# A change to a kernel

A Trainium2 kernel in Tile. Each change is traced through the code before it is run; then its result is given, and at the end why.

## The inputs

From the reference program:

~~~python
kernel_name = 'mk_cond_resid_d1_seqx_r2_c37050'
_drawn_inputs = setup_inputs
def setup_inputs(seed: int=0):
    np.random.seed(seed)
    _w = jnp.asarray
    def _rec_inputs():
        import jax
        import jax.numpy as jnp
        _rk = jax.random.key(seed)
        x = 7.22e-05 + 1 * jax.random.normal(jax.random.fold_in(_rk, 1), (8, 512, 1024), jnp.float32)
        _lenS = 512 - jax.random.randint(jax.random.fold_in(_rk, 7), (8,), 0, max(1, 512 // 4) + 1, jnp.int32)
        _lenS2 = 512 - jax.random.randint(jax.random.fold_in(_rk, 8), (8,), 0, max(1, 512 // 4) + 1, jnp.int32)
        cond_2048 = jax.random.bernoulli(jax.random.fold_in(_rk, 11), 0.5063, (8, 1024)).astype(jnp.float32)
        return (x, cond_2048)
    x, cond_2048 = _rec_inputs()
    def _L0_cond_setup():
        import jax, jax.numpy as jnp
        import numpy as np
        NH = 8
        NEG = -1e+30
        key = jax.random.key(seed)
        k1, k2, k3, k4 = jax.random.split(key, 4)
        B, D, T = (4, 512, 1024)
        x = jax.random.normal(k1, (B, D, T), dtype=jnp.float32)
        mask = jax.random.randint(k2, (B, T), 0, 2).astype(jnp.float32)
        lim = float(np.sqrt(6.0 / (D + D)))
        Wq = jax.random.uniform(k3, (D, D), dtype=jnp.float32, minval=-lim, maxval=lim)
        Wo = jax.random.uniform(k4, (D, D), dtype=jnp.float32, minval=-lim, maxval=lim)
        return {'x': x, 'mask': mask, 'Wq': Wq, 'Wo': Wo}
    _L0_cond_all = _L0_cond_setup()
    _L0_cond_in = {k: v for k, v in _L0_cond_all.items() if k in ('Wq', 'Wo')}
    del _L0_cond_all
    return {'x': x, 'cond_2048': cond_2048, 'L0_cond_Wq': _L0_cond_in['Wq'], 'L0_cond_Wo': _L0_cond_in['Wo']}
def setup_inputs(seed=0):
    import zlib
    import numpy as np
    out = dict(_drawn_inputs(seed))
    spreads = {}
    factors = {}
    for name, (base, spread) in spreads.items():
        noise = np.random.default_rng([zlib.crc32(name.encode()), seed]).standard_normal(out[name].shape)
        drawn = base * np.exp(spread * noise) if base else spread * noise
        out[name] = jnp.asarray(drawn.astype(out[name].dtype))
    for name, factor in factors.items():
        out[name] = (out[name] * factor).astype(out[name].dtype)
    return out
~~~

## The kernel

This version passes the check below. Parts that the changes do not touch are left out, as marked.

~~~python
import math
from collections import defaultdict, deque
from contextlib import ExitStack
import concourse.bass as bass
import concourse.tile as tile
from concourse import mybir
from concourse.masks import make_identity
from concourse._compat import with_exitstack
F32 = mybir.dt.float32
I32 = mybir.dt.int32
AF = mybir.ActivationFunctionType
ALU = mybir.AluOpType
# ... lines 13 to 18 left out
Q = 32
SHORT = 536
LONG = 576
TINY = 1e-26
@with_exitstack
def attention_of_all_tokens(ctx, tc, x, mask, out, ident, wqT, woT):
    nc = tc.nc
    B, D, T = x.shape
    P = 128
    DK = D // NH
    SCALE = 1.0 / math.sqrt(DK)
    ND = D // P
    NT = T // P
# ... lines 32 to 34 left out
    A = P // Q
    sb = ctx.enter_context(tc.tile_pool(name="gsb", bufs=2))
# ... lines 37 to 63 left out
    def prep_tasks(b, pr):
# ... lines 65 to 89 left out
        def values():
# ... lines 91 to 99 left out
        if (b, pr) not in vds:
# ... lines 101 to 108 left out
    es, rs, sums, ris, tes, rbs, cTs, avs = {}, {}, {}, {}, {}, {}, {}, {}
    def scores(u):
        b, pr, h, c = u
# ... lines 112 to 134 left out
        es[u] = e
    def turn(u):
        b, pr, h, c = u
# ... lines 138 to 144 left out
        b, pr, h = head
        nm = "%d_%d_%d" % head
        ri = ris.pop(head)
        pt = bank(f"pr_{nm}")
# ... lines 149 to 159 left out
    def attend(head, part):
        b, pr, h = head
        nm = "%d_%d_%d" % head
# ... lines 163 to 166 left out
        for g in range(part * A // 2, (part + 1) * A // 2):
            for t in range(NT):
                m = t % 2
                for a in range(A):
                    nc.tensor.matmul(
                        av[a][m * DK : (m + 1) * DK, 0 : NT * Q],
                        v4[a * Q : (a + 1) * Q, :, A * t + g],
                        r[a * Q : (a + 1) * Q, A * t + g, :, :].rearrange("p c j -> p (c j)"),
# ... lines 175 to 179 left out
        rows = slice(h * DK, (h + 1) * DK)
        if h == 0:
            tes[b, pr] = [
                sb.tile([P, NT, A, Q], F32, tag=f"te{m}", name=f"te{m}_{nm}", bufs=1)
                for m in range(2)
            ]
            cTs[b, pr] = [
# ... lines 187 to 189 left out
        for a in range(A):
            for m in range(2):
                nc.scalar.copy(
                    te[m][rows, :, a, :],
                    av[a][m * DK : (m + 1) * DK, 0 : NT * Q].rearrange("p (c j) -> p c j", j=Q),
# ... lines 195 to 197 left out
        for n in range(NN):
            cols = slice(n * NB, (n + 1) * NB)
            nc.gpsimd.tensor_tensor(
                flat[0][rows, cols], flat[0][rows, cols], flat[1][rows, cols], ALU.add
            )
            nc.gpsimd.tensor_tensor(
                cTs[b, pr][n][rows, :], flat[0][rows, cols], rbs[b, pr][rows, cols], ALU.mult
            )
        if h == 1 and pr == ND - 1:
            outs.extend(lambda ec=ec, n=n: output(b, ec, n) for n in range(NN) for ec in range(ND))
    def output(b, ec, n):
        nm = f"{b}_{ec}_{n}"
        cols = slice(n * NB, (n + 1) * NB)
        xr = sb.tile([P, NB], F32, tag="xr", name=f"xr_{nm}")
        nc.sync.dma_start(xr, x[b, ec * P : (ec + 1) * P, cols])
        po = bank(f"po_{nm}")
        for dc in range(ND):
            nc.tensor.matmul(
                po,
                woT[:, dc, ec * P : (ec + 1) * P],
                cTs[b, dc][n],
                start=(dc == 0),
                stop=(dc == ND - 1),
            )
        o = sb.tile([P, NB], F32, tag="o", name=f"o_{nm}")
        nc.scalar.copy(o, po)
        nc.gpsimd.tensor_tensor(o, o, xr, ALU.add)
        nc.scalar.dma_start(out[b, ec * P : (ec + 1) * P, cols], o)
    order = [(b, pr) for b in range(B) for pr in range(ND)]
    heads = [(b, pr, h) for b, pr in order for h in range(2)]
    preps, outs = deque(), deque()
    with tc.manual_schedule():
# ... lines 230 to 235 left out
        last = None
        for i in range(len(heads) + 1):
            head = heads[i] if i < len(heads) else None
            before = heads[i - 1] if i else None
            if head:
# ... lines 241 to 245 left out
                elif pr == ND - 2 and b + 1 < B:
                    load_batch(b + 1)
                    load_mask(b + 1)
            for s in range(NT // 2):
                for c in (2 * s, 2 * s + 1):
                    if head:
                        scores((*head, c))
                    if last:
                        turn(last)
                        if last[3] == NT - 1:
                            invert(last[:3])
                    last = (*head, c) if head else None
# ... lines 258 to 270 left out
def attention_of_kept_tokens(ctx, tc, x, mask, wq, wo, out, ident, wqT, woT, verdict, flag):
    nc = tc.nc
    B, D, T = x.shape
    P = 128
    DK = D // NH
    SCALE = 1.0 / math.sqrt(DK)
    ND = D // P
    NT = T // P
    NB = 512
    NN = T // NB
    A = P // Q
    K = D // Q
    NQ = 4
    TA = T // A
    NC = -(-LONG // P)
    LAST = NC - 1
    LP = LAST * P
    W = NC * P
# ... lines 289 to 300 stand in the diff
    ps = ctx.enter_context(tc.tile_pool(name="fps", bufs=2, space=PSUM))
    dr = ctx.enter_context(tc.tile_pool(name="fdr", bufs=2, space=DRAM))
    keep = ctx.enter_context(tc.tile_pool(name="keep", bufs=1))
    within = keep.tile([P, Q], F32, name="within")
    share_of_one = keep.tile([P, 1], F32, name="share_of_one")
    key = keep.tile([P, NC], F32, name="key")
    kept = keep.tile([P, B], F32, name="kept")
    origin = keep.tile([P, NT], I32, name="origin")
    block_origin = keep.tile([P, B, NT], I32, name="block_origin")
    pads = keep.tile([P, B, NC], F32, name="pads")
    pens = keep.tile([P, B, NC], F32, name="pens")
    blanks = keep.tile([P, B, NC], F32, name="blanks")
    low = keep.tile([P, 2, LAST], F32, name="low")
    lowest = keep.tile([P, DK], F32, name="lowest")
    sums = [keep.tile([P, 2, NC], F32, name=f"sums_{i}") for i in range(2)]
    ris = [keep.tile([P, Q], F32, name=f"ris_{i}") for i in range(2)]
    homes = [keep.tile([B * NT, P], F32, name=f"home_{i}") for i in range(2)]
# ... lines 318 to 320 left out
    rows_of_x = [dr.tile([T + 1, D], F32, name=f"xd_{b}", bufs=1) for b in range(B)]
    def banks(name, tag="t"):
        return ps.tile([P, 2, NB], F32, tag=tag, name=name, bufs=2 if tag == "s" else 1)
    def flip(to, block, r):
        nc.tensor.matmul(to, block, ident[heads[r], heads[r]], start=True, stop=True)
    behind = mybir.DependencyInfo(mybir.DependencyClass.Sync, mybir.DependencyReason.DATA)
    reads = {}
    def follow(mm, read):
        if read:
            tc.add_manual_dep(mm.ins, read, behind, reason="other row tiles' banks")
# ... lines 331 to 343 left out
    def load_piece(b, i, queue=None):
        half, a = divmod(i, A)
        if i == 0:
            xs[b] = sb.tile([P, K, TA], F32, tag="x", name=f"x_{b}", bufs=2)
        ks = slice(half * K // 2, (half + 1) * K // 2)
        (queue or nc.sync).dma_start(
            xs[b][a * Q : (a + 1) * Q, ks, :], by_quarters(x[b])[a][:, ks, :]
        )
    def load_natural(b, r, to):
        features = x[b].rearrange("(d p) t -> d p t", d=ND)
        for d in range(ND):
            nc.sync.dma_start(to[:, d, :], features[d][:, r * NB : (r + 1) * NB])
    def turn_first(i, pt, x0):
        r, at = divmod(i * P, NB)
# ... lines 358 to 361 left out
        tag = "oc" if i < 3 else "xin"
        xt = sb.tile([P, D], F32, tag=tag, name=f"xt_0_{i}", bufs=3 if i < 3 else NC)
        nc.scalar.copy(xt, pt[:, i % 2, :])
        nc.gpsimd.dma_start(rows_of_x[0][i * P : (i + 1) * P, :], xt)
    def turn(b, i):
        n = NT // NQ
        xt = sb.tile([P, n, D], F32, tag="xt", name=f"xt_{b}_{i}", bufs=2)
        nc.vector.transpose(
            xt.rearrange("p i (k f) -> p i k f", f=Q),
# ... lines 371 to 377 left out
    def add_features(b, i):
        if i == 0:
            xbars[b] = sb.tile([P, K], F32, tag="xbar", name=f"xbar_{b}")
        ks = slice(i * K // NQ, (i + 1) * K // NQ)
        nc.vector.tensor_reduce(xbars[b][:, ks], xs[b][:, ks, :], axis=AX.X, op=ALU.add)
    def place_ranks(b):
        rank = sb.tile([P, T], F32, tag="rank", name=f"rank_{b}", bufs=1)
        found = sb.tile([P, NC], F32, tag="found", name=f"found_{b}")
        if b:
            source = sb.tile([P, NC], I32, tag="source", name=f"source_{b}")
        else:
            source = keep.tile([P, NC], I32, name="source_0")
# ... lines 390 to 396 left out
    def search(b, i):
        rank, found, source = searches[b]
        junk = sb.tile([P, T], F32, tag="junk", name=f"junk_{b}_{i}", bufs=1)
        col = slice(i, i + 1)
        n = T - i * P
        nc.vector.tensor_scalar(
            junk[:, :n], rank[:, i * P :], key[:, col], 0.0, ALU.is_le, ALU.add, accum_out=found[:, col]
        )
        nc.vector.tensor_scalar(source[:, col], found[:, col], float(i * P), None, ALU.add)
    def gather(b, i):
# ... lines 407 to 409 left out
        xin = sb.tile([P, D], F32, tag="xin", name=f"xin_{b}_{i}", bufs=NC)
# ... lines 411 to 417 left out
    def place_columns(b):
        if b not in xcs:
            xcs[b] = sb.tile([P, ND, NK + 1], F32, tag="xc", name=f"xc_{b}", bufs=2)
        return xcs[b]
    def collect(b, i, pt, at=256):
        n = sizes[i]
        xin, xc = xins[b][i], place_columns(b)
        for d in range(ND):
            for r in range(n // DK):
                for c in range(2):
                    flip(
                        pt[heads[c], r, at + d * DK : at + (d + 1) * DK],
                        xin[heads[r], d * P + c * DK : d * P + (c + 1) * DK],
                        r,
                    )
        def end(copy=nc.vector.tensor_copy):
            if i < LAST:
                copy(
# ... lines 436 to 453 left out
    def put_mean(b, pt, wide):
        xc = place_columns(b)
        at = 384
# ... lines 457 to 466 left out
        def end():
            half = sb.tile([P, ND], F32, tag="half", name=f"half_{b}")
# ... lines 469 to 481 left out
    def project(pair, sweep, read=None):
        b, pr = pair
# ... lines 484 to 503 left out
        copy = nc.scalar.copy(qT[:, :NK].rearrange("p (s k) -> p s k", s=2), pq[:, :, :KH])
# ... lines 505 to 507 left out
        b, pr = pair
# ... lines 509 to 538 left out
    def turn_last_values(pair, pt):
# ... lines 540 to 543 left out
        def end():
            copy = nc.vector.tensor_copy(
# ... lines 546 to 567 left out
        b, pr = pair
# ... lines 569 to 581 left out
        b, pr = pair
# ... lines 583 to 588 left out
    es, rbs, cTs, avs, begun = {}, {}, {}, {}, set()
    def scores(pair, c):
        qT, nm = qTs[pair], "%d_%d_%d" % (*pair, c)
        acc = sums[pair[1] % 2]
        if c < LAST:
            e = sb.tile([P, 2, 2, KH], F32, tag="e", name=f"e_{nm}", bufs=4)
            s = [banks(f"s_{nm}_{h}", "s") for h in range(2)]
            for hf in range(2):
                for h in range(2):
                    for r in range(2):
                        to = slice(r * DK, (r + 1) * DK)
                        at = c * P + r * DK
                        nc.tensor.matmul(
                            s[h][to, hf, :KH],
                            qT[heads[h], at : at + DK],
                            qT[heads[h], hf * KH : (hf + 1) * KH],
# ... lines 605 to 607 left out
            of = [t[:, :, :KH] for t in s]
        else:
            e = sb.tile([P, 2, KH], F32, tag="el", name=f"el_{nm}")
            s = banks(f"s_{nm}", "s")
            for h in range(2):
                for hf in range(2):
                    to = slice(hf * DK, (hf + 1) * DK)
                    nc.tensor.matmul(
                        s[to, h, :KH],
                        qT[heads[h], LP : LP + DK],
                        qT[heads[h], hf * KH : (hf + 1) * KH],
# ... lines 619 to 621 left out
            of = [s[:, h, :KH] for h in range(2)]
        for h in range(2):
# ... lines 624 to 631 left out
            if h == 0:
                reads["scores"] = act.ins.name
        es[pair, c] = e
    def weigh(pair, c, cross, read=None):
        v, e = vs[pair], es[pair, c]
        first = (pair, c) not in begun
        begun.add((pair, c))
        if c == 0 and first:
            avs[pair] = banks("av_%d_%d" % pair, "av")
        for r in range(2):
            rows = slice(r * DK, (r + 1) * DK)
            hf = r ^ cross
            for h in range(2):
                mm = nc.tensor.matmul(
                    avs[pair][heads[h], hf, :KH],
                    v[rows, c, heads[h]],
                    e[rows, h, hf, :] if c < LAST else e[rows, h, :],
                    start=(c == 0 and first),
                    stop=(c == LAST),
                )
                if r == h == 0:
                    follow(mm, read and reads[read])
    def weigh_behind(pair, before, c, read):
        cross = c in (2, 4)
        if c == 0:
            if before:
                weigh(before, LAST - 1, cross, read)
                weigh(before, LAST, cross)
        elif c == 1:
            weigh(pair, 0, cross)
        else:
            weigh(pair, c - 2, cross, read)
            weigh(pair, c - 1, cross)
    def place_contexts(pair):
        cTs[pair] = sb.tile([P, NK], F32, tag="cT", name="cT_%d_%d" % pair, bufs=2 * ND)
        return cTs[pair]
    def by_halves(t):
        return t[:, :NK].rearrange("p (s k) -> p s k", s=2)
    def end_values(pair):
        copy = nc.scalar.copy(by_halves(place_contexts(pair)), avs.pop(pair)[:, :, :KH])
        reads["contexts"] = copy.ins.name
    def end_values_last(pair):
        cT, av = place_contexts(pair), avs.pop(pair)
        for hf in range(2):
            cols = slice(hf * KH, (hf + 1) * KH)
            nc.vector.tensor_tensor(cT[:, cols], av[:, hf, :KH], rbs[pair][:, cols], ALU.mult)
        nc.vector.tensor_copy(cT[:, NK - 1 : NK], qms.pop(pair))
    def spread(pair, inv):
        rb = rbs[pair] = sb.tile([P, W], F32, tag="rb", name="rb_%d_%d" % pair)
        pt = banks("rb_%d" % pair[1])
        for i in range(NC):
            g, at = divmod(i, LAST)
            for h in range(2):
                nc.tensor.matmul(
                    pt[heads[h], g, at * P : (at + 1) * P],
# ... lines 687 to 691 left out
        nc.scalar.copy(rb[:, LP:], pt[:, 1, :P])
        nc.scalar.copy(rb[:, :LP], pt[:, 0, :])
    def inverses(pair):
        b, pr = pair
        acc, ri = sums[pr % 2], ris[pr % 2]
        nc.vector.tensor_tensor(
            acc, acc, shares.pop(pair).unsqueeze(1).to_broadcast([P, 2, NC]), ALU.add
# ... lines 699 to 701 left out
        inv = ri[:, : 2 * NC].rearrange("p (h c) -> p h c", h=2)
# ... lines 703 to 706 left out
    def invert(pair):
        b, pr = pair
        inverses(pair)
        rt = sb.tile([P, Q], F32, tag="rt", name=f"rt_{b}_{pr}")
        nc.vector.transpose(rt, ris[pr % 2])
        row = rows[pair] = dr.tile([2, NC, A, Q], F32, tag="row", name=f"row_{b}_{pr}")
        for a in range(A):
            nc.sync.dma_start(
                row[:, :, a, :].rearrange("h c j -> (h c) j"), rt[a * Q : a * Q + 2 * NC, :]
            )
    def load_inverses(pair):
        row = rows.pop(pair)
        rb = sb.tile([P, W], F32, tag="rb", name="rb_%d_%d" % pair)
        for h in range(2):
            nc.sync.dma_start(
                rb[h * DK : (h + 1) * DK, :],
                row[h].rearrange("c a j -> (c a j)").partition_broadcast(DK),
            )
        rbs[pair] = rb
    def sum_last(pair):
        rb = rbs[pair]
        end = rb[:, LP : LP + DK]
        nc.vector.tensor_tensor(end, end, rb[:, LP + DK : W], ALU.add)
        nc.vector.tensor_tensor(lowest, lowest, end, ALU.min)
        nc.vector.tensor_scalar(end, end, TINY, None, ALU.max)
        nc.vector.reciprocal(end, end)
    def contexts(pair):
        sum_last(pair)
        cT, rb = cTs[pair], rbs.pop(pair)
        nc.vector.tensor_tensor(cT, cT, rb[:, :NK], ALU.mult)
        nc.vector.tensor_copy(cT[:, NK - 1 : NK], qms.pop(pair))
    ods, gs, wholes, pos = {}, {}, {}, {}
    def place_outputs(b):
# ... lines 740 to 823 stand in the diff
        store_result(b, i, oc, nc.sync)
    def load_rows(b, i):
        g = sb.tile([P, D], F32, tag="g", name=f"g_{b}_{i}", bufs=NT)
        nc.sync.dma_start(g, by_tokens(rows_of_x[b][:T, :])[:, i, :])
        gs[b, i] = g
    def finish_blocks(b, i):
        if i == 0:
            wholes[b] = sb.tile([P, K, TA], F32, tag="x", name=f"whole_{b}", bufs=2)
        nc.vector.transpose(
            in_blocks(wholes[b], b)[:, i],
            gs.pop((b, i)).rearrange("p (k f) -> p k f", f=Q),
        )
    def store_whole(b, i, queue=None):
        half, a = divmod(i, A)
        ks = slice(half * K // 2, (half + 1) * K // 2)
        (queue or nc.sync).dma_start(
            by_quarters(out[b])[a][:, ks, :], wholes[b][a * Q : (a + 1) * Q, ks, :]
        )
    def fetch_last(b):
        for i in range(NT):
            tag, bufs = ("xin", NC) if i < NC else ("g", NT)
            g = sb.tile([P, D], F32, tag=tag, name=f"g_{b}_{i}", bufs=bufs)
            most = min(NK, END + (i + 1) * P)
# ... lines 847 to 853 left out
    def fetch(b, i):
        nc.gpsimd.indirect_dma_start(
# ... lines 856 to 859 left out
            compute_op=ALU.add,
        )
    residual = []
    def load_residual(r):
        t = sb.tile([P, ND, NK + 1], F32, tag="xc", name=f"residual_{r}", bufs=2)
        load_natural(B - 1, r, t[:, :, :NB])
        residual.append(t)
    def finish_tokens(b, i):
        r, at = divmod(i * P, NB)
        xr = residual[r][:, :, at : at + P]
        pt = banks(f"o_{b}_{i}", ("t", "av")[i % 2])
# ... lines 871 to 873 left out
        nc.vector.tensor_tensor(xr, o, xr, ALU.add)
# ... lines 875 to 883 left out
    def load_weights(w, nm, queue=None):
        weights[nm] = []
        for e in range(ND):
            t = sb.tile([P, D], F32, tag="g", name=f"{nm}_{e}", bufs=NT)
            (queue or nc.sync).dma_start(t, w[e * P : (e + 1) * P, :])
            weights[nm].append(t)
    def turn_weights(nm, d, pt):
        to = pt[:, d % 2, :]
        for e in range(ND):
            nc.tensor.transpose(
                to[:, e * P : (e + 1) * P], weights[nm][e][:, d * P : (d + 1) * P], ident
            )
        nc.scalar.copy(wqT[:, d, :], to)
    def turn_outputs(d):
        pt = banks(f"wo_t{d}")
        for e in range(ND):
            for r in range(2):
                for c in range(2):
                    at = d * P + c * DK
                    flip(
                        pt[heads[c], r, e * DK : (e + 1) * DK],
                        weights["wo"][e][heads[r], at : at + DK],
                        r,
                    )
        nc.scalar.copy(
            woT[:, d, :].rearrange("p (e r m) -> p r e m", e=ND, r=2),
            pt[:, :, :E].rearrange("p r (e m) -> p r e m", e=ND),
        )
    def early():
        BC = B * NT
# ... lines 914 to 932 left out
        before = keep.tile([BC, B, NT], F32, name="before")
# ... lines 934 to 943 left out
        nc.gpsimd.iota(
            key, pattern=[[P, NC]], base=0, channel_multiplier=1, allow_small_or_imprecise_dtypes=True
# ... lines 946 to 948 left out
        nc.vector.tensor_reduce(
            within, ident.rearrange("p (a f) -> p f a", a=A), axis=AX.X, op=ALU.add
        )
        seen["zero"] = keep.tile([1, D], F32, name="zero")
# ... lines 953 to 958 left out
        nc.vector.tensor_reduce(totals[:, 0:1], mrow, axis=AX.X, op=ALU.add)
        nc.vector.tensor_tensor(odd, mrow, mrow, ALU.mult)
        nc.vector.tensor_tensor(odd, odd, mrow, ALU.not_equal)
        nc.vector.tensor_reduce(totals[:, 1:2], odd, axis=AX.X, op=ALU.add)
        nc.vector.tensor_copy(spread, totals.unsqueeze(2).to_broadcast([BC, 2, P]))
        pt = banks("mcol_t")
        pr = pt[:, 1, :]
        nc.tensor.transpose(pt[:, 0, :BC], mrow, ident[:BC, :BC])
        mcol = keep.tile([P, BC], F32, name="mcol")
        nc.scalar.copy(mcol, pt[:, 0, :BC])
# ... lines 969 to 972 left out
        pk = banks("kept_t", "av")[:, 0, :]
        nc.tensor.matmul(pk[:, 0:B], spread[:, 0, :], same, start=True, stop=True)
        nc.tensor.matmul(pk[:, B : B + 1], spread[:, 1, :], ones[:BC, 0:1], start=True, stop=True)
        rank = keep.tile([BC, P], F32, name="rank_row")
        nc.scalar.copy(rank, pr[:BC, :P])
# ... lines 978 to 982 left out
        pt = banks("rank_t", "s")
# ... lines 984 to 992 left out
        nc.scalar.copy(searches[0][0].rearrange("p (r n) -> p r n", r=NN), pt)
        pt = None
        for i in range(NT):
            if i % 2 == 0:
                pt = banks(f"xt_0_{i}", ("s", "t", "av", "s")[i // 2])
            turn_first(i, pt, x0)
        nc.vector.tensor_scalar(key[DK:P, LAST:NC], key[DK:P, LAST:NC], float(-DK), None, ALU.add)
        nc.vector.tensor_reduce(most[:, 0:1], kept, axis=AX.X, op=ALU.max)
        nc.vector.tensor_tensor(most[:, 0:1], most[:, 0:1], most[:, 1:2], ALU.add)
# ... lines 1002 to 1005 left out
        for i in range(NC):
            search(0, i)
# ... lines 1008 to 1019 left out
        nc.vector.tensor_reduce(xbar, x0, axis=AX.X, op=ALU.add)
        for d in range(ND):
            if d % 2 == 0:
                pt = banks(f"wq_t{d}", ("t", "av")[d // 2])
            turn_weights("wq", d, pt)
    def count_blanks():
        for c in range(LAST):
            nc.vector.tensor_scalar(blanks[:, :, c], kept, -1.0, float(NK), ALU.mult, ALU.add)
        nc.vector.tensor_scalar(
            blanks[:DK, :, LAST], kept[:DK, :], -1.0, float(KH), ALU.mult, ALU.add
        )
        nc.vector.tensor_scalar(blanks[:DK, :, LAST], blanks[:DK, :, LAST], 0.0, None, ALU.max)
        nc.vector.tensor_scalar(
            blanks[DK:P, :, LAST], kept[DK:P, :], -1.0, float(NK), ALU.mult, ALU.add
        )
        nc.vector.tensor_scalar(
            blanks[DK:P, :, LAST], blanks[DK:P, :, LAST], float(KH), None, ALU.min
        )
    def rank_rows():
        BC = B * NT
        rowed = seen["rowed"]
        total = sb.tile([BC, 1], F32, tag="total", name="row_totals", bufs=1)
        nc.vector.tensor_reduce(total, rowed, axis=AX.X, op=ALU.add)
        wide = sb.tile([BC, P], F32, tag="junk", name="row_spread", bufs=1)
        nc.vector.tensor_copy(wide, total.to_broadcast([BC, P]))
        pt = banks("row_t", "av")
        nc.tensor.transpose(pt[:, 0, :BC], rowed, ident[:BC, :BC])
        turned = sb.tile([P, BC], F32, tag="turned", name="row_turned", bufs=1)
        nc.vector.tensor_copy(turned, pt[:, 0, :BC])
        nc.tensor.matmul(pt[:BC, 1, :P], turned, seen["upto"], start=True, stop=False)
# ... lines 1050 to 1056 left out
        rank = seen["rank"] = sb.tile([BC, P], F32, tag="rank_rows", name="rank_rows", bufs=1)
        nc.vector.tensor_copy(rank, pt[:BC, 1, :P])
        nc.sync.dma_start(ranks, rank)
    def place_all():
        mrow, rank = seen["rowed"], seen["rank"]
        home, wrap = homes
        nc.vector.tensor_scalar(home, rank, float(-NK), None, ALU.add)
        nc.vector.tensor_tensor(home, home, mrow, ALU.mult)
        nc.vector.tensor_scalar(home, home, float(NK - 1 + END), None, ALU.add)
        nc.vector.tensor_scalar(wrap, home, float(NK), float(-NK), ALU.is_ge, ALU.mult)
        nc.vector.tensor_tensor(home, home, wrap, ALU.add)
# ... lines 1068 to 1071 left out
            nc.sync.dma_start(placed[:, :B, :], places_of.rearrange("b (p i) -> p b i", i=NT))
            nc.sync.dma_start(placed[:, B, :], places_of[B - 1].rearrange("(c p) -> p c", p=P))
        seen["placed"] = placed
    def turn_places():
        nc.vector.tensor_copy(block_origin, seen["placed"][:, :B, :])
        nc.vector.tensor_copy(origin, seen["placed"][:, B, :])
    def plan():
        todo = defaultdict(list)
        def put(at, task, *args, rank=0):
            todo[at].append((rank, task, args))
        def middle(ahead, take):
            pt = banks("v_%d_%d" % ahead)
            ends = [turn_values(ahead, pt)]
            if take:
                ends.append(collect(*take, pt))
            for end in ends:
                end()
        def alone(take):
# ... lines 1090 to 1155 stand in the diff
                put((b, pr, 0), project, ahead, 0, rank=6)
# ... lines 1157 to 1208 stand in the diff
            for i in range(NT):
# ... lines 1210 to 1216 stand in the diff
        put((last, 1, 3), load_residual, 0, rank=8)
        put((last, 2, 3), load_residual, 1, rank=8)
        put((last, 3, 2), begin_outputs, last, (0, LAST), rank=11)
        put((last, 3, 3), begin_outputs, last, (1, 2), rank=11)
        put((last, 3, 4), begin_outputs, last, (3,), rank=11)
        for d in range(ND):
            put((0, d // 2, 3 + d % 2), turn_outputs, d, rank=12)
        put((0, 1, 1), place_all, rank=1)
        put((0, 1, 3), load_places, rank=1)
        put((0, 2, 1), turn_places, rank=1)
        for b in range(2, B):
            put((0, 2, b % NC), end_rows, b, rank=2)
        return todo
    def late(n):
        fit_to(n)
        for d in (ods, pqs, pos, xcs, es, partials, reads):
            d.clear()
        begun.clear()
        residual.clear()
        for i in range(NC):
            gather(0, i)
        count_blanks()
        for i in range(2 * A):
            load_piece(1, i, nc.gpsimd)
# ... lines 1241 to 1244 left out
        nc.vector.tensor_scalar(xcs[0][:, :, NK], seen["xbar"], 1.0 / T, None, ALU.mult)
        for i in range(NC):
            pt = banks(f"xc_0_{i}", ("av", "t")[i % 2])
            collect(0, i, pt, 0)()
        project_first(pairs[0])
        pt = banks("v_0_0", "s")
        turn_values(pairs[0], pt)()
        square(pairs[0])
        pt = banks("x_0_0", "s")
# ... lines 1254 to 1260 left out
        for p, pair in enumerate(pairs):
# ... lines 1262 to 1265 left out
            for c in range(NC):
# ... lines 1267 to 1272 left out
                scores(pair, c)
                run(0, 1)
                run(5, 10)
                weigh_behind(
                    pair, before, c, "queries" if c == 2 and p and not final else "scores"
# ... lines 1278 to 1294 left out
        last = pairs[-1]
        weigh_behind(None, last, 0, "partials")
        spread(last, inverses(last))
        sum_last(last)
        end_values_last(last)
        po = [banks("po_%d" % i, tag) for i, tag in enumerate(("t", "s", "s"))]
        for j, i in enumerate((0, LAST, *range(1, LAST))):
            end_output(B - 1, i, po[j // 2][:, j % 2, :])
        for i in range(3, NT):
            finish_blocks(B - 2, i)
# ... lines 1305 to 1310 left out
        pt = banks("worst_t", "av")
# ... lines 1312 to 1323 left out
def turn_all_weights(ctx, tc, weights, ident):
    nc = tc.nc
    P, ND, D = weights[0][1].shape
    sb = ctx.enter_context(tc.tile_pool(name="wsb", bufs=2 * ND))
    ps = ctx.enter_context(tc.tile_pool(name="wps", bufs=2, space=PSUM))
    for k, (w, wT) in enumerate(weights):
        rows = []
        for e in range(ND):
            t = sb.tile([P, D], F32, tag="w", name=f"w_{k}_{e}")
            nc.sync.dma_start(t, w[e * P : (e + 1) * P, :])
            rows.append(t)
        for d in range(ND):
            pt = ps.tile([P, D], F32, tag="wt", name=f"wt_{k}_{d}")
# ... lines 1337 to 1340 left out
            nc.scalar.copy(wT[:, d, :], pt)
# ... lines 1342 to 1350 left out
):
    nc = tc.nc
    B, D, T = x.shape
    P = 128
    ND = D // P
    const = ctx.enter_context(tc.tile_pool(name="const", bufs=1))
    ident = const.tile([P, P], F32, name="ident")
    wqT = const.tile([P, ND, D], F32, name="wqT")
    woT = const.tile([P, ND, D], F32, name="woT")
# ... lines 1360 to 1401 left out
~~~

## The check

Each version is built for the chip and then run in the instruction-level simulator with its race detector on. The run must end, and the outputs must be finite and agree with the reference within bounds. A version can fail by a data race, a semaphore race, a deadlock, NaN or inf, wrong values, a read of memory that it has not written, or a refusal by the build. The simulator fills memory that was never written with NaN and refuses most reads of bytes that still belong to an earlier tile. Tile gives a tile its slot at its first write; tiles of one tag take their slots in the order in which the code first writes them, while other ready work may be reordered; a deadlock over slots is found when the kernel is built.

## Change 1, to the kernel above

~~~diff
--- before.py
+++ after.py
@@ -289,12 +289,14 @@
     QW = LP + DK
     E = NB // 2
     assert LP < SHORT < LONG == QW and DK == P // 2 and TA == NT * Q
-    NK = KH = END = 0
+    NK = KH = END = SH = SW = 0
     sizes, places = [], []
     heads = [slice(h * DK, (h + 1) * DK) for h in range(2)]
     def fit_to(n):
-        nonlocal NK, KH, END
+        nonlocal NK, KH, END, SH, SW
         NK, KH, END = n, n // 2, n - LP
+        SH = Q if END <= Q else DK
+        SW = SH * ND
         sizes[:] = [P] * LAST + [DK]
         places[:] = [slice(END + c * P, END + (c + 1) * P) for c in range(LAST)] + [slice(0, END)]
     sb = ctx.enter_context(tc.tile_pool(name="fsb", bufs=2))
@@ -740,84 +742,91 @@
         if b not in ods:
             ods[b] = dr.tile([NK, D], F32, tag="od", name=f"od_{b}")
         return ods[b]
-    def products(po, b, i, chunks, sweep, read=None):
+    def products(po, b, i, sweep, read=None):
         for pr in range(ND):
             for r in range(2):
                 eb = r ^ sweep
                 for c in range(2):
-                    if i < LAST:
-                        to = po[heads[c], eb, :E]
-                        at, es = i * P + c * DK, slice(eb * E, (eb + 1) * E)
-                    else:
-                        to = po[heads[c], eb, E : E + P]
-                        at, es = NK - DK, slice((2 * eb + c) * P, (2 * eb + c + 1) * P)
                     mm = nc.tensor.matmul(
-                        to,
-                        cTs[b, pr][heads[r], at : at + DK],
-                        woT[heads[r], pr, es],
-                        start=(sweep == 0 and pr == 0 and i == chunks[0]),
-                        stop=(sweep == 1 and pr == ND - 1 and i == chunks[-1]),
+                        po[heads[c], eb, :E],
+                        cTs[b, pr][heads[r], i * P + c * DK : i * P + (c + 1) * DK],
+                        woT[heads[r], pr, eb * E : (eb + 1) * E],
+                        start=(sweep == 0 and pr == 0),
+                        stop=(sweep == 1 and pr == ND - 1),
                     )
                     if sweep == 1 and pr == r == c == 0:
                         follow(mm, reads[read])
+    def short_products(po, b):
+        for pr in range(ND):
+            for r in range(2):
+                for j in range(P // SH):
+                    nc.tensor.matmul(
+                        po[j * SH : (j + 1) * SH, r, :SW],
+                        cTs[b, pr][heads[r], NK - SH : NK],
+                        woT[heads[r], pr, j * SW : (j + 1) * SW],
+                        start=(pr == 0),
+                        stop=(pr == ND - 1),
+                    )
     def place_result(b, i):
         return sb.tile([P, D], F32, tag="oc", name=f"oc_{b}_{i}", bufs=3)
-    def as_result(oc, i):
-        return oc.rearrange("p (s e) -> p s e", s=2) if i < LAST else (
-            oc[:, :E].rearrange("p (s e) -> p s e", s=2)
-        )
-    def of_banks(po, i):
-        return po[:, :, :E] if i < LAST else po[:, :, E : E + P]
     def store_result(b, i, oc, queue):
         od = place_outputs(b)
         if i < LAST:
             queue.dma_start(od[places[i], :], oc)
             return
-        for c in range(2):
+        for j in range(P // SH):
             queue.dma_start(
-                od[places[i], :].rearrange("t (s c e) -> c t s e", s=2, c=2)[c],
-                as_result(oc, i)[(c + 1) * DK - END : (c + 1) * DK],
-            )
-    def output(b, chunks, sweep, read=None):
+                od[places[i], j * SW : (j + 1) * SW], oc[(j + 1) * SH - END : (j + 1) * SH, :SW]
+            )
+    def output(b, i, sweep, read=None):
         if sweep == 0:
-            pos[b, chunks] = banks("po_%d_%d" % (b, chunks[0]))
-        po = pos[b, chunks]
-        for i in chunks:
-            products(po, b, i, chunks, sweep, read)
+            pos[b, i] = banks("po_%d_%d" % (b, i))
+        products(pos[b, i], b, i, sweep, read)
         if sweep == 0:
             return
-        for i in chunks:
-            oc = place_result(b, i)
-            nc.scalar.copy(as_result(oc, i), of_banks(po, i))
-            store_result(b, i, oc, nc.gpsimd)
+        oc = place_result(b, i)
+        nc.scalar.copy(oc.rearrange("p (s e) -> p s e", s=2), pos.pop((b, i))[:, :, :E])
+        store_result(b, i, oc, nc.gpsimd)
+    def short_output(b, po, at=0):
+        oc = place_result(b, LAST)
+        half = sb.tile([P, E], F32, tag="short", name=f"short_{b}", bufs=1)
+        nc.vector.tensor_copy(half[:, :SW], po[:, 0, at : at + SW])
+        nc.vector.tensor_tensor(oc[:, :SW], half[:, :SW], po[:, 1, at : at + SW], ALU.add)
+        store_result(b, LAST, oc, nc.gpsimd)
     partials = {}
     def whole_products(po, b, i, first, last):
         for pr in range(first, last):
             if i < LAST:
-                blocks = [(po, cTs[b, pr][:, i * P : (i + 1) * P], woT[:, pr, :])]
+                at, n, w = i * P, P, D
             else:
-                w = woT[:, pr, :].rearrange("p (s c e) -> p c s e", s=2, c=2)
-                blocks = [
-                    (
-                        po[heads[c], :E].rearrange("p (s e) -> p s e", s=2),
-                        cTs[b, pr][:, NK - DK : NK],
-                        w[:, c],
-                    )
-                    for c in range(2)
-                ]
-            for to, left, right in blocks:
-                nc.tensor.matmul(to, left, right, start=(pr == first), stop=(pr == last - 1))
-    def begin_outputs(b, chunks, tag="t"):
-        po = banks("pa_%d_%d" % (b, chunks[0]), tag)
+                at, n, w = NK - SH, SH, SW
+            for j in range(P // n):
+                nc.tensor.matmul(
+                    po[j * n : (j + 1) * n, :w],
+                    cTs[b, pr][:, at : at + n],
+                    woT[:, pr, j * w : (j + 1) * w],
+                    start=(pr == first),
+                    stop=(pr == last - 1),
+                )
+    def whole_output(b, chunks):
+        po = banks("po_%d_%d" % (b, chunks[0]))
         for j, i in enumerate(chunks):
-            n = D if i < LAST else E
+            n = D if i < LAST else SW
+            whole_products(po[:, j, :], b, i, 0, ND)
+            oc = place_result(b, i)
+            nc.scalar.copy(oc[:, :n], po[:, j, :n])
+            store_result(b, i, oc, nc.gpsimd)
+    def begin_outputs(b, chunks):
+        po = banks("pa_%d_%d" % (b, chunks[0]))
+        for j, i in enumerate(chunks):
+            n = D if i < LAST else SW
             whole_products(po[:, j, :], b, i, 0, ND - 1)
             pa = sb.tile([P, D], F32, tag="xin", name=f"pa_{b}_{i}", bufs=NC)
             copy = nc.scalar.copy(pa[:, :n], po[:, j, :n])
             reads["partials"] = copy.ins.name
             partials[i] = pa
     def end_output(b, i, po):
-        n = D if i < LAST else E
+        n = D if i < LAST else SW
         whole_products(po, b, i, ND - 1, ND)
         oc = place_result(b, i)
         nc.vector.tensor_tensor(oc[:, :n], po[:, :n], partials[i][:, :n], ALU.add)
@@ -1090,66 +1099,74 @@
             pt = banks("xc_%d_%d" % take)
             collect(*take, pt)()
         extra = {}
-        def begin_end(ahead, take, mean):
+        def begin_end(ahead, take, mean, short):
             pt = extra[ahead] = banks("x_%d_%d" % ahead, "s")
             ends = [turn_last_values(ahead, pt)]
             if take:
                 ends.append(collect(*take, pt, P))
             if mean:
                 ends.append(put_mean(mean, pt, seen.pop(("wide", mean))))
+            if short is not None:
+                short_products(pt, short)
             for end in ends:
                 end()
+            if short is not None:
+                short_output(short, pt, P)
             top_of(ahead)
         def end_end(pair):
             bias_of(pair, extra.pop(pair))
             blank_share(pair)
         def widen(b):
             seen["wide", b] = spread_mean(b)
-        takes, shorts, means = {}, {}, {}
+        takes, lasts, means, shorts = {}, {}, {}, {}
         for n in range(1, B):
             m = n - 2
             if n == 1:
-                loads = None
-                turns = [(0, 0, 1), (0, 0, 2), (0, 0, 3), (0, 1, 0)]
-                finds = [(0, 0, 0), (0, 0, 3), (0, 0, 4), (0, 1, 1), (0, 1, 2)]
-                feats = [(0, 0, 2), (0, 1, 2), (0, 1, 3), (0, 1, 3)]
-                pulls = [(0, 1, 1), (0, 1, 2), (0, 1, 3), (0, 1, 4), (0, 2, 0)]
-                turned = [(0, 2, 2), (0, 2, 3), (0, 2, 3), (0, 2, 4)]
-                shorts[0, 2], means[0, 1] = n, n
+                loads = []
+                turns = [(0, 0, 1), (0, 0, 1), (0, 0, 2), (0, 0, 2)]
+                finds = [(0, 0, 0), (0, 0, 0), (0, 1, 0), (0, 1, 0), (0, 1, 1)]
+                feats = [(0, 1, 1), (0, 1, 1), (0, 1, 2), (0, 1, 2)]
+                pulls = [(0, 1, 0), (0, 1, 1), (0, 1, 2), (0, 1, 3), (0, 1, 4)]
+                turned = [(0, 1, 4), (0, 2, 2), (0, 2, 3), (0, 2, 4)]
+                means[0, 2], lasts[0, 2] = n, (n, LAST)
             elif n == 2:
-                loads = [(0, 1, i // 2) for i in range(8)]
-                turns = [(0, 2, 2), (0, 2, 3), (0, 3, 2), (0, 3, 3)]
-                finds = [(0, 2, 0), (0, 3, 0), (1, 0, 0), (1, 0, 1), (1, 1, 0)]
-                feats = [(0, 3, 0), (0, 3, 1), (0, 3, 3), (1, 0, 3)]
-                pulls = [(1, 0, 0), (1, 0, 1), (1, 0, 3), (1, 1, 0), (1, 1, 1)]
-                turned = [(1, 0, 3), (1, 0, 4), (1, 1, 2), (1, 2, 2)]
+                loads = [(0, 0, 2 + i // 3) for i in range(8)]
+                turns = [(0, 2, 0), (0, 2, 1), (0, 3, 0), (0, 3, 1)]
+                finds = [(0, 2, 1), (0, 3, 0), (0, 3, 1), (1, 0, 0), (1, 1, 0)]
+                feats = [(0, 3, 2), (0, 3, 2), (0, 3, 2), (1, 0, 2)]
+                pulls = [(0, 3, 4), (1, 0, 0), (1, 0, 1), (1, 0, 3), (1, 1, 1)]
+                turned = [(1, 0, 2), (1, 0, 4), (1, 1, 2), (1, 2, 2)]
             else:
                 loads = [(m - 1, 3, i // 2) for i in range(8)]
-                turns = [(m, 0, 2), (m, 0, 3), (m, 1, 2), (m, 1, 3)]
+                turns = [(m, 0, 0), (m, 0, 1), (m, 0, 2), (m, 0, 2)]
                 finds = [(m, 2, 0), (m, 3, 0), (m + 1, 0, 0), (m + 1, 1, 0), (m + 1, 1, 1)]
-                feats = [(m, 0, 3), (m, 1, 3), (m, 2, 3), (m, 2, 3)]
+                feats = [(m, 1, 0), (m, 1, 1), (m, 1, 2), (m, 1, 2)]
                 pulls = [(m, 2, 4), (m, 3, 3), (m + 1, 0, 3), (m + 1, 1, 3), (m + 1, 1, 4)]
                 turned = [(m, 3, 2), (m + 1, 0, 2), (m + 1, 1, 2), (m + 1, 2, 2)]
             if n > 1:
-                shorts[n - 1, 2], means[n - 1, 0] = n, n
+                lasts[n - 1, 2], means[n - 1, 0] = (n, LAST), n
                 put((m, 1, 4), load_ranks, n, rank=2)
-                for i, at in enumerate(loads):
-                    put(at, load_piece, n, i, rank=1)
+            for i, at in enumerate(loads):
+                put(at, load_piece, n, i, rank=1)
             for i, at in enumerate(turns):
-                put(at, turn, n, i, rank=2)
+                put(at, turn, n, i, rank=20)
             for i, at in enumerate(feats):
-                put(at, add_features, n, i, rank=3)
+                put(at, add_features, n, i, rank=21)
             b, pr = [at for at in means if means[at] == n][0]
-            put((b, pr, 3), widen, n, rank=4)
+            put((b, pr, 3), widen, n, rank=19)
             for i in range(NC):
-                put(finds[i], search, n, i, rank=1)
+                put(finds[i], search, n, i, rank=18)
                 put(pulls[i], gather, n, i, rank=2)
                 if i == LAST:
                     continue
-                if turned[i][2] == 2 and turned[i][:2] not in takes:
+                if turned[i][2] == 2:
                     takes[turned[i][:2]] = (n, i)
+                elif turned[i] == (0, 1, 4):
+                    lasts[0, 1] = (n, i)
                 else:
                     put(turned[i], alone, (n, i), rank=12)
+        for b in range(B - 2):
+            shorts[b + 2, 0] = b
         for p, (b, pr) in enumerate(pairs[:-1]):
             ahead = pairs[p + 1]
             if p:
@@ -1157,52 +1174,43 @@
                 put((b, pr, 1), project, ahead, 1, "contexts", rank=11)
             else:
                 put((b, pr, 0), project, ahead, 1, "bias", rank=6)
-            short = shorts.get((b, pr))
             put((b, pr, 2), middle, ahead, takes.get((b, pr)), rank=11)
             put((b, pr, 3), square, ahead, rank=11)
             put(
                 (b, pr, 4),
                 begin_end,
                 ahead,
-                short and (short, LAST),
+                lasts.get((b, pr)),
                 means.get((b, pr)),
+                shorts.get((b, pr)),
                 rank=-2,
             )
             put((b, pr, 4), end_end, ahead, rank=7)
         for b in range(B - 1):
             m = b + 2
-            if b < B - 3:
+            slots = [(m, i // NC, i % NC) for i in range(ND * NC)]
+            if b < B - 2:
                 for i in range(LAST - 1):
-                    put((b + 1, i + 1, 3), output, b, (i,), 0, rank=6)
-                    put((b + 1, i + 1, 4), output, b, (i,), 1, "values", rank=6)
-                put((m, 0, 3), output, b, (LAST - 1, LAST), 0, rank=6)
-                put((m, 0, 4), output, b, (LAST - 1, LAST), 1, "values", rank=6)
-                slots = [(m, i // NC, i % NC) for i in range(2 * NC * 2)]
+                    put((b + 1, i + 1, 3), output, b, i, 0, rank=6)
+                    put((b + 1, i + 1, 4), output, b, i, 1, "values", rank=6)
+                put((m, 0, 3), output, b, LAST - 1, 0, rank=6)
+                put((m, 0, 4), output, b, LAST - 1, 1, "values", rank=6)
                 firsts, fetches = slots[2:10], slots[7:15]
-                ends = [(2, 2), (2, 3), (2, 4), (3, 2), (3, 3), (3, 3), (3, 3), (3, 4)]
+                ends = [(2, 2), (2, 2), (2, 2), (3, 0), (3, 1), (3, 2), (3, 2), (3, 2)]
+                if b == B - 3:
+                    fetches = [slots[7 + i // 2] for i in range(NT)]
+                    ends = [(1, 4), (2, 0), (2, 0), (2, 1), (2, 1), (2, 2), (2, 2), (2, 3)]
                 ends = [(m, *at) for at in ends]
-                sends = [(m + 1, i // NC, i % NC) for i in range(8)]
-            elif b == B - 3:
-                for i in range(2):
-                    put((b + 1, i + 1, 3), output, b, (i,), 0, rank=6)
-                    put((b + 1, i + 1, 4), output, b, (i,), 1, "values", rank=6)
-                put((b + 1, 3, 3), output, b, (2,), 0, rank=-1)
-                put((b + 1, 3, 3), output, b, (2,), 1, "scores", rank=15)
-                put((b + 1, 3, 4), output, b, (LAST - 1, LAST), 0, rank=-1)
-                put((b + 1, 3, 4), output, b, (LAST - 1, LAST), 1, "scores", rank=15)
-                firsts = [(6, 3, 1), (6, 3, 2), (6, 3, 3), (6, 3, 4)]
-                firsts += [(7, 0, 0), (7, 0, 0), (7, 0, 1), (7, 0, 1)]
-                fetches = [(7, 0, 1 + i // 2) for i in range(NT)]
-                ends = [(7, 0, 3), (7, 0, 4), (7, 1, 0), (7, 1, 0)]
-                ends += [(7, 1, 1), (7, 1, 2), (7, 1, 2), (7, 1, 3)]
-                sends = [(7, 1, 4)] + [(7, 2, i // 2) for i in range(7)]
+                if b < B - 3:
+                    sends = [(m + 1, i // NC, i % NC) for i in range(8)]
+                else:
+                    sends = [(m, 2, 4)] + [(m, 3, i // 2) for i in range(7)]
             else:
                 for i, at in enumerate([(7, 1, 3), (7, 1, 4), (7, 2, 3), (7, 2, 4)]):
                     chunks = (i,) if i < LAST - 1 else (LAST - 1, LAST)
-                    put(at, output, b, chunks, 0, rank=-1)
-                    put(at, output, b, chunks, 1, "scores", rank=15)
-                slots = [(7, i // NC, i % NC) for i in range(2 * NC * 2)]
-                firsts = slots[7:15]
+                    put(at, whole_output, b, chunks, rank=11)
+                firsts = [(7, 2, 0), (7, 2, 1), (7, 2, 2), (7, 2, 2), (7, 2, 3), (7, 2, 3)]
+                firsts += [(7, 2, 4), (7, 2, 4)]
                 fetches = [(7, 3, 1 + i // 2) for i in range(NT)]
                 ends = [(7, 3, 3), (7, 3, 4), (7, 3, 4)]
                 sends = []
@@ -1210,7 +1218,7 @@
                 put(firsts[i], load_rows, b, i, rank=1)
                 put(fetches[i], fetch, b, i, rank=3)
             for i, at in enumerate(ends):
-                put(at, finish_blocks, b, i, rank=1.5)
+                put(at, finish_blocks, b, i, rank=22)
             for i, at in enumerate(sends):
                 put(at, store_whole, b, i, rank=4)
         last = B - 1
~~~

### Trace

1. The hunks in order.
 - `fit_to` gains `SH = Q if END <= Q else DK` and `SW = SH * ND`.
 - `products` loses the LAST chunk. `short_products` and `short_output` are new: a PSUM tile, columns `:SW`, and an SBUF tag "short" of [P, 256] F32 with one buffer. `store_result` and `whole_products` take the SH/SW layout. `whole_output` is new, on PSUM tag "t".
 - `begin_end` gains `short`, placed in the "s" tile `x_...`, which it shares with `turn_last_values`, `collect` and `put_mean`.
 - The plan moves turns, searches, gathers and loads, and adds dictionaries `lasts` and `shorts`. Outputs, fetches, finishes and sends get new times.

2. Sizes. D=512, ND=4, DK=64, P=128, Q=32, LP=512, NC=5, LAST=4. `LP < SHORT < LONG == QW` gives 576. Taking n as one of the capacities 536 or 576, END is 24 or 64. Then SH=32, SW=128, or SH=64, SW=256. In both cases P//SH * SW = 512 = D, so the blocks j cover all output features. `woT[..., j*SW:(j+1)*SW]` stays in bounds.

3. `store_result` for LAST: rows `(j+1)*SH-END : (j+1)*SH`, with END<=SH, of `oc`, whose block j holds tokens NK-SH..NK. The last END rows of it are NK-END..NK. With NK=536 these are tokens 512..536. But `places[LAST]` is `slice(0, END)`; the other chunks go to END+c*P, the same rotation as before, and `homes` is computed with `NK - 1 + END` and a wrap. The target is [END, SW] and the source [END, SW]. This closes.

4. `whole_products`. For i<LAST, n=P and one j: `po[0:128, :512]`, one bank. For LAST, n=SH: outputs at partitions j*SH, a multiple of 32, with K=128. Each j has its own quadrant or pair of quadrants, so the Trainium skill's zero region (bank times written quadrants) keeps `start=(pr == first)` of one j from clearing another's bits. Column tiles may share a bank on disjoint partitions. This closes. `end_output` and `begin_outputs` use the same `n = SW`.

5. `products` after the cut: bank eb = r ^ sweep, sweep 0 then 1, so in one sweep row tile r writes its own bank, and the crossing waits through `follow`. The start flag now falls on sweep 0, pr 0 for each c and eb: quadrant halves `heads[c]`, separate banks. Four starts, four distinct regions. In the old code a second chunk in the bank relied on cleared bits; that chunk is gone. This closes.

6. `short_products` flags. r=0 writes bank 0 and r=1 bank 1, so the two row tiles have different banks. For pr=0, j=0..3 each start their own quadrant (SH=32). pr=1..3 accumulate. Legal, and `cTs[b, pr][heads[r], NK-SH:NK]` against `woT[heads[r], ...]` has equal partitions. The flags close.

7. Where does `short_products` write within the shared tile? Its header is `def short_products(po, b):` and its target is `po[j * SH : (j + 1) * SH, r, :SW]`. The call is `short_products(pt, short)`, with `pt` the whole tile. So it writes columns 0..SW of both banks: 0..128 or 0..256.

8. Where does `short_output` read? The call is `short_output(short, pt, P)`, and it reads `po[:, 0, at : at + SW]` and `po[:, 1, at : at + SW]` with at=128: columns 128..256 for SW=128, or 128..384 for SW=256. The write has no such offset. Does some other writer fill those columns under that tile?

9. Test at the first trip. `for b in range(B - 2): shorts[b + 2, 0] = b` gives keys (2,0) to (7,0). At (2,0): `lasts` has keys (0,1), (0,2) and (n-1,2), so `lasts.get((2,0))` is None and `collect` at P does not run. `means[n - 1, 0]` gives means[2,0]=3, and `put_mean` begins at `at = 384`. `turn_last_values(ahead, pt)` is partly left out, but it also runs in trips where `collect(*take, pt, P)` fills 128..384 of the same tile before any `end()`, so its results must lie outside those columns. `pt` is fresh at each call: `extra[ahead] = banks("x_%d_%d" % ahead, "s")`. `top_of` comes after the read and `end_end` later still.

10. Hence at (2,0) with SW=128, columns 128..256 of both banks have no writer in this tile before `nc.vector.tensor_copy(half[:, :SW], po[:, 0, at : at + SW])`. With SW=256, columns 128..256 are written by the short products but 256..384 are not. Either way the read covers PSUM bytes that this tile never wrote. Tag "s" rotates over two slots used by the `scores` tiles, so those bytes still belong to an earlier tile, and the simulator refuses that.

11. A second effect of the same missing offset: the matmuls write columns 0..SW with `start` set before the `end()` of `turn_last_values` runs. That tile's part left for the last values is below P by the layout of step 9, so it would be overwritten and the last value chunk would be wrong too. That is wrong data, met in value only at the final comparison; the refused read stops the run first.

12. Does an earlier trip fail in another way? Slot rotation of tag "x": x_3 at (0,3), x_4 at (1,3), whole_0 at (2,2), x_5 at (2,3). whole_0 takes x_3's slot, last read by `feats` at (1,1,2). x_5 takes x_4's, last read at (2,1,2). whole_1 at (3,2) follows the sends of whole_0 at (3,0) and (3,1). whole_5 at (7,1,4) follows the sends of whole_3 at (6,0), (6,1). No cycle.

13. Tag "g" at the end: g_6_0 at (7,2,0) takes g_5_0's slot, finished at (7,1,4). g_6_3 at (7,2,2) needs g_5_3, finished at (7,2,1). g_6_7 at (7,2,4) needs g_5_7, finished at (7,2,3). These close. For b=5 the last fetch is slot 10, (7,2,0), before the finish at (7,2,3), and its loads end at (7,1,4).

14. Collects for n=1: `turned` gives lasts[0,1]=(1,0), takes[0,2]=(1,1) and two `alone`; lasts[0,2]=(1,4) is set beside `means`. Gathers at (0,1,0) to (0,1,4) come before each. The "short" tile adds 1 KiB per partition; the total cannot be formed from the printed lines. The `half` buffer is SBUF, so the add has one PSUM input, as the Trainium skill requires of VectorE.

15. Weighing. The mismatch of steps 7 to 10 occurs on every schedule that runs the kept-token path, at the first short output, (2,0,4), with either capacity. It is ahead of the overwritten values, which would show only as wrong numbers. The forecast is a refused read of PSUM bytes that the `x_...` tile has not written, in `short_output`; wrong values is the remaining possibility should that read be let through.

Verdict before the run: it reads memory that it has not written, or goes out of bounds (chance of passing: 4 in 100).

### Result

The version read memory that it had not written, or went out of bounds.

~~~text
RuntimeError: Attempt to read data for psum tensor x_2_1_2923 (id: 146) accessed memory that's potentially conflicting with
  - s_2_0_3_0_2876 (line 325, id: 143)
~~~

## Trying a fix

Steps 7 to 10 found it. `x_2_1_2923` (id 146) is the tile of `begin_end` at (2, 0, 4); the conflicting owner is `s_2_0_3_0_2876` (id 143, line 325), an earlier score tile. `short_products` needs the offset P that `short_output` already uses.

~~~diff
--- before.py
+++ after.py
@@ -757,10 +757,10 @@
                     if sweep == 1 and pr == r == c == 0:
                         follow(mm, reads[read])
-    def short_products(po, b):
+    def short_products(po, b, at=0):
         for pr in range(ND):
             for r in range(2):
                 for j in range(P // SH):
                     nc.tensor.matmul(
-                        po[j * SH : (j + 1) * SH, r, :SW],
+                        po[j * SH : (j + 1) * SH, r, at : at + SW],
                         cTs[b, pr][heads[r], NK - SH : NK],
                         woT[heads[r], pr, j * SW : (j + 1) * SW],
@@ -1108,5 +1108,5 @@
                 ends.append(put_mean(mean, pt, seen.pop(("wide", mean))))
             if short is not None:
-                short_products(pt, short)
+                short_products(pt, short, P)
             for end in ends:
                 end()
~~~

Both sides now use columns 128 to 128 + SW, at most 384, of each bank. That leaves the last values likely below 128 and the mean from 384 alone. No `collect` shares a trip with a short output, and the earlier writes precede the new start flags. No space is added. The remaining risk is a fault later in the new plan, such as a race, which the refused read hid. Chance of passing: 80 in 100.

The patched version passed the check.

The run confirms the offset: with `at` = P the products are read where they are written, and the new schedule passes in the simulator; the patched version was not run on a chip. The patch cures the fault and gives up no part of the change and no overlap. Reading at column 0 instead would likely meet the last values. That these stay below 128, and that the mean keeps to 384 and up, rests on left-out lines.

## Why change 1 failed

The deciding rule comes from the check's statement: most reads of bytes that still belong to an earlier tile are refused. Before the change the LAST chunk was written to `po[heads[c], eb, E : E + P]` and read through `of_banks` as `po[:, :, E : E + P]`, so writer and reader agreed.

A chip would be harmed: PSUM keeps old data, so leftover scores would be read in place of all the products with SW = 128, and products of other columns and old data with SW = 256 (not run).

The trace in hindsight. One detail of step 1 is false: the plan does not add a dictionary `shorts`. The old line `takes, shorts, means = {}, {}, {}` already had it; only `lasts` is new, taking over the old use of `shorts`. Nothing later rests on this. Steps 7 to 10 decided it and hold.

Recounted and right: the keys of `lasts` and `means` at (2,0), the slots of tags "x" and "g" in steps 12 and 13, and the 1 KiB of "short".

Step 2 guesses the capacities 536 and 576; the fault holds for either. Steps 9 and 11 infer the columns of `turn_last_values` from left-out lines. Their second fault, last values overwritten from column 0, was not shown by a run of its own. The patched version starts its products at P and so avoids those columns. The slot and space doubts of steps 12 to 14 were settled already when change 1 was built, before the refused read.

To carry over. When a new producer and a new consumer share a borrowed PSUM tile, compare the column offset each one uses, and check on the first trip which writer fills every column read when the optional writers of that tile are absent.
